# A change to a kernel

A Trainium2 kernel in Tile for eight cores. Each change is traced through the code before it is run; then its result is given, and at the end why.

## The inputs

From the reference program:

~~~python
kernel_name = 'mk_conv_attn_hybrid_d2_conv_nhwc96_acec33'
~~~

The reference program's inputs, by name, type and shape, before any split over the cores:

~~~text
x: bfloat16 [8, 64, 64, 96]
L0_conv_in_proj_w: bfloat16 [384, 96]
L0_conv_conv_w: bfloat16 [192, 1, 3, 3]
L0_conv_conv_b: bfloat16 [192]
L0_conv_x_proj_w: bfloat16 [4, 38, 192]
L0_conv_dt_proj_w: bfloat16 [4, 192, 6]
L0_conv_dt_proj_b: bfloat16 [4, 192]
L0_conv_A_logs: bfloat16 [768, 16]
L0_conv_Ds: bfloat16 [768]
L0_conv_ln_g: bfloat16 [192]
L0_conv_ln_b: bfloat16 [192]
L0_conv_out_proj_w: bfloat16 [96, 192]
L1_attn_Wqkv: bfloat16 [96, 288]
L1_attn_bqkv: bfloat16 [288]
L1_attn_Wff: bfloat16 [96, 96]
L1_attn_bff: bfloat16 [96]
L1_ffn_W1: bfloat16 [384, 96]
L1_ffn_b1: bfloat16 [384]
L1_ffn_W2: bfloat16 [96, 384]
L1_ffn_b2: bfloat16 [96]
~~~

## The kernel

This version passes the check below. Parts that the changes do not touch are left out, as marked.

~~~python
import concourse.bass as bass
from concourse import mybir
from concourse.masks import make_identity
BF = mybir.dt.bfloat16
F16 = mybir.dt.float16
F32 = mybir.dt.float32
U16 = mybir.dt.uint16
ACT = mybir.ActivationFunctionType
OP = mybir.AluOpType
AX = mybir.AxisListType
PSUM = bass.MemoryType.PSUM
DRAM = bass.MemoryType.DRAM
L = 4096
HL = 2048
D = 192
def input_shard_spec():
    return {"x": (("core_a", "core_b", "hbm"), None, None, None)}
def bc(ap, shape):
    return ap.to_broadcast(shape)
def kernel(tc, ins, outs):
    nc = tc.nc
    x_d = ins["x"][0].rearrange("h w c -> (h w) c")
    out_d = outs[0]
    from contextlib import ExitStack
    with ExitStack() as top:
        cst = top.enter_context(tc.tile_pool(name="cst", bufs=1))
        drm = top.enter_context(tc.tile_pool(name="drm", bufs=1, space=DRAM))
        main_stack = top.enter_context(ExitStack())
        identf = cst.tile([128, 128], F32, name="identf")
        make_identity(nc, identf[:])
        ident = cst.tile([128, 128], BF, name="ident")
        nc.vector.tensor_copy(ident[:], identf[:])
        sel = cst.tile([128, 16, 8, 16], BF, name="sel")
        nc.gpsimd.tensor_copy(
            sel[:], bc(ident[:].rearrange("p (g j) -> p g j", g=16).unsqueeze(3), [128, 16, 8, 16]))
        self_f = cst.tile([128, 8], F32, name="self_f")
        nc.vector.tensor_reduce(self_f[:], identf[:].rearrange("p (j n) -> p j n", n=16), axis=AX.X, op=OP.add)
        selY = cst.tile([128, 8], BF, name="selY")
        nc.vector.tensor_copy(selY[:], self_f[:])
        eighth = cst.tile([128, 128], BF, name="eighth")
        nc.vector.memset(eighth[:], 0.125)
        mhalf = cst.tile([128, 32], F32, name="mhalf")
        nc.vector.memset(mhalf[:], -0.5)
        acol = cst.tile([128, 96], F32, name="acol")
        alog = cst.tile([128, 96], BF, name="alog")
        dtb = cst.tile([128, 6], F32, name="dtb")
        wbcA = cst.tile([128, 2, 64], BF, name="wbcA")
        wbcB = cst.tile([128, 2, 64], BF, name="wbcB")
        wdA = cst.tile([128, 4, 128], BF, name="wdA")
        wdB = cst.tile([128, 4, 128], BF, name="wdB")
        wdA2 = cst.tile([128, 2, 128], BF, name="wdA2")
        wdB2 = cst.tile([128, 2, 128], BF, name="wdB2")
        for t in (wbcB, wdB, wdB2):
            nc.gpsimd.memset(t[:], 0.0)
        diagA = cst.tile([128, 128], BF, name="diagA")
        diagB = cst.tile([128, 64], BF, name="diagB")
        def quant(v):
            u = v.bitcast(U16)
            nc.vector.tensor_scalar(out=u, in0=u, scalar1=3221225472.0, scalar2=3221225472.0, op0=OP.add,
                                    op1=OP.subtract)
        idh = cst.tile([128, 128], F16, name="idh")
        nc.gpsimd.tensor_copy(idh[:], identf[:])
        wo1 = cst.tile([128, 96], BF, name="wo1")
        wo2 = cst.tile([128, 96], BF, name="wo2")
        nc.gpsimd.memset(wo2[:], 0.0)
        lgf = cst.tile([128, 4], F32, name="lgf")
        wq = cst.tile([97, 288], BF, name="wq")
        wff = cst.tile([96, 96], BF, name="wff")
        bff = cst.tile([1, 96], BF, name="bff")
        wqTb = cst.tile([96, 97], BF, name="wqTb")
        maskb = cst.tile([96, 96], BF, name="maskb")
        w1T = cst.tile([96, 384], F16, name="w1T")
        w2T = cst.tile([128, 3, 96], F16, name="w2T")
        b1q = cst.tile([128, 3], F32, name="b1q")
        b2q = cst.tile([128, 96], F16, name="b2q")
        wzT = cst.tile([96, 192], BF, name="wzT")
        y13D = drm.tile([L, D], BF, name="y13D")
        bcD = [drm.tile([64, L], BF, name=f"bcD{p}") for p in range(2)]
        xnD = drm.tile([96, L], BF, name="xnD")
        duD = [[drm.tile([128, L], BF, name=f"duD{p}{t}") for t in range(3)] for p in range(2)]
        big = main_stack.enter_context(tc.tile_pool(name="big", bufs=1))
        X13A = big.tile([128, 2, HL], BF, name="X13A", tag="xb0")
        X13B = big.tile([128, 2, HL], BF, name="X13B", tag="xb1")
        X02A = big.tile([128, 2, HL], BF, name="X02A")
        X02B = big.tile([128, 2, HL], BF, name="X02B")
        with tc.tile_pool(name="pro", bufs=1) as pro, tc.tile_pool(name="pps", bufs=1, space=PSUM) as pps:
            wzero = pro.tile([128, 512], BF, name="wzero")
            nc.vector.memset(wzero[:], 0.0)
            def warm(n):
                wp_ = pps.tile([128, 512], F32, name="warm", tag="cv", bufs=4)
                for _ in range(n):
                    nc.tensor.matmul(wp_[:], wzero[:, 0:128], wzero[:], start=True, stop=True)
            xl = pro.tile([128, 4, 8, 96], BF, name="xl")
# ... lines 94 to 96 left out
            winA = pro.tile([128, 96], BF, name="winA")
            winB = pro.tile([128, 96], BF, name="winB")
            wz1 = pro.tile([128, 96], BF, name="wz1")
            wz2 = pro.tile([64, 96], BF, name="wz2")
# ... lines 101 to 107 left out
            cwA = pro.tile([128, 9], BF, name="cwA")
            cwB = pro.tile([128, 9], BF, name="cwB")
# ... lines 110 to 113 left out
            cb16 = pro.tile([128, 2], BF, name="cb16")
# ... lines 115 to 117 left out
            cbf = pro.tile([128, 2], F32, name="cbf")
            nc.vector.tensor_copy(cbf[:], cb16[:])
            def prep_tail_weights():
                wo = pro.tile([96, D], BF, name="wo")
                nc.gpsimd.dma_start(out=wo[:], in_=ins["L0_conv_out_proj_w"][:, :])
                lgb = pro.tile([128, 4], BF, name="lgb")
# ... lines 124 to 128 left out
                p = pps.tile([128, 2, 96], BF, name="wtp", tag="tp", bufs=2)
# ... lines 130 to 137 left out
                qtp = pps.tile([96, 97], BF, name="qtp", tag="tp", bufs=2)
                nc.tensor.transpose(qtp[:], wq[:, 0:96], ident[0:97, 0:97])
                nc.vector.tensor_copy(wqTb[:], qtp[:])
                e6 = pro.tile([6, 6, 16], F32, name="e6")
                nc.vector.tensor_copy(e6[:], bc(identf[0:6, 0:6].unsqueeze(2), [6, 6, 16]))
                mkp = pps.tile([96, 96], F32, name="mkp", tag="tp", bufs=2)
# ... lines 144 to 146 left out
                w1 = pro.tile([128, 3, 96], BF, name="w1")
                nc.gpsimd.dma_start(out=w1[:], in_=ins["L1_ffn_W1"].rearrange("(a p) c -> p a c", p=128))
                w2 = pro.tile([96, 384], BF, name="w2")
                nc.gpsimd.dma_start(out=w2[:], in_=ins["L1_ffn_W2"][:, :])
                b1 = pro.tile([128, 3], BF, name="b1")
                nc.gpsimd.dma_start(out=b1[:], in_=ins["L1_ffn_b1"].rearrange("(a p) -> p a", p=128))
                b2 = pro.tile([128, 96], BF, name="b2")
                nc.gpsimd.dma_start(out=b2[:], in_=ins["L1_ffn_b2"].rearrange("(o d) -> o d", o=1).to_broadcast([128, 96]))
                b1h = pro.tile([128, 3], F16, name="b1h")
# ... lines 156 to 160 left out
                for a in range(3):
                    p = pps.tile([96, 128], BF, name="w1p", tag="tp", bufs=2)
                    nc.tensor.transpose(p[:], w1[:, a, :], ident[:])
                    nc.vector.tensor_copy(w1T[:, 128 * a:128 * a + 128], p[:])
                    p = pps.tile([128, 96], BF, name="w2p", tag="tp", bufs=2)
# ... lines 166 to 170 left out
            wt = pro.tile([96, 18, 128], BF, name="wt")
            for t, (w_, c_) in enumerate(((winA, cwA), (winB, cwB))):
                sc = pro.tile([128, 9, 96], BF, name="sc", tag="sc", bufs=2)
                nc.vector.tensor_tensor(out=sc[:], in0=bc(w_[:].unsqueeze(1), [128, 9, 96]),
                                        in1=bc(c_[:].unsqueeze(2), [128, 9, 96]), op=OP.mult)
                for q in range(3):
                    wp = pps.tile([96, 3, 128], BF, name="wp", tag="tp", bufs=2)
# ... lines 178 to 180 left out
            xp = pro.tile([96, 66, 66], BF, name="xp")
# ... lines 182 to 184 left out
            for q in range(4):
                for jg in range(2):
                    tp = pps.tile([96, 4, 128], BF, name="tp", tag="tp", bufs=2)
                    for j in range(4):
                        nc.tensor.transpose(tp[:, j, :], xl[:, q, 4 * jg + j, :], ident[:])
                    nc.scalar.copy(xpv[:, q, 4 * jg:4 * jg + 4], tp[:].rearrange("c j (h w) -> c j h w", w=8))
            warm(8)
            st = pro.tile([96, 8, 6], F32, name="st")
            for i in range(8):
                nc.vector.bn_stats(st[:, i, :], xp[:, 1 + 8 * i:9 + 8 * i, 1:65])
            mv = pro.tile([96, 2], F32, name="mv")
            nc.vector.bn_aggr(mv[:], st[:].rearrange("p a b -> p (a b)"))
            ms = pro.tile([96, 2], F32, name="ms")
# ... lines 198 to 200 left out
            e3 = pro.tile([32, 32, 3], F32, name="e3")
            nc.vector.tensor_copy(e3[:], bc(identf[0:32, 0:32].unsqueeze(2), [32, 32, 3]))
            gmp = pps.tile([96, 96], F32, name="gmp", tag="tp", bufs=2)
            e3f = e3[:].rearrange("p a b -> p (a b)")
            nc.tensor.matmul(gmp[:], e3f, e3f, start=True, stop=True)
            gm = pro.tile([96, 96], F32, name="gm")
            nc.vector.tensor_copy(gm[:], gmp[:])
            gsp = pps.tile([96, 2], F32, name="gsp", tag="tp", bufs=2)
            nc.tensor.matmul(gsp[:], gm[:], ms[:], start=True, stop=True)
            gs = pro.tile([96, 2], F32, name="gs")
            nc.vector.tensor_scalar(out=gs[:], in0=gsp[:], scalar1=1.0 / 3.0, scalar2=None, op0=OP.mult)
            warm(8)
            gv = pro.tile([96, 4], F32, name="gv")
# ... lines 214 to 220 left out
            zp = pps.tile([96, 192], BF, name="zp", tag="tp", bufs=2)
# ... lines 222 to 224 left out
            xn = pro.tile([96, 4, 8, 128], BF, name="xn")
# ... lines 226 to 229 left out
            def prep_scalars():
                al = pro.tile([96, 128], BF, name="al")
                nc.sync.dma_start(out=al[:], in_=ins["L0_conv_A_logs"].rearrange("(q j) n -> q (j n)", j=8))
                alp = pps.tile([128, 96], BF, name="alp", tag="tp", bufs=2)
# ... lines 234 to 236 left out
                dt16 = pro.tile([128, 6], BF, name="dt16")
# ... lines 238 to 243 left out
                ds16 = pro.tile([128, 8], BF, name="ds16")
# ... lines 245 to 247 left out
                dsum = pro.tile([128, 2], F32, name="dsum")
# ... lines 249 to 251 left out
            def prep_proj():
                rd = pro.tile([38, 4, 192], BF, name="rd")
                nc.gpsimd.memset(rd[:], 0.0)
                dtl = pro.tile([128, 4, 6], BF, name="dtl")
                dtl2 = pro.tile([64, 4, 6], BF, name="dtl2")
# ... lines 257 to 259 left out
                for k in range(4):
                    dp = pps.tile([6, 192], BF, name="dp", tag="tp", bufs=2)
# ... lines 262 to 264 left out
                xpw = pro.tile([38, 4, 256], BF, name="xpw")
# ... lines 266 to 268 left out
                for k in range(4):
                    ph, hi = (0, k // 2) if k % 2 == 1 else (1, k // 2)
                    for t in range(2):
                        wx = pps.tile([128, 224], F32, name="wx", tag="tp", bufs=2)
# ... lines 273 to 276 left out
                        if t == 0:
                            nc.vector.tensor_copy(wbcA[:, ph, 32 * hi:32 * hi + 32], wx[:, 0:32])
                            nc.scalar.copy(wdA[:, k, :], wx[:, 32:160])
                            nc.vector.tensor_copy(wdA2[:, ph, 64 * hi:64 * hi + 64], wx[:, 160:224])
                        else:
                            r = slice(64 * ph, 64 * ph + 64)
                            nc.vector.tensor_copy(wbcB[r, ph, 32 * hi:32 * hi + 32], wx[r, 0:32])
                            nc.scalar.copy(wdB[r, k, :], wx[r, 32:160])
                            nc.vector.tensor_copy(wdB2[r, ph, 64 * hi:64 * hi + 64], wx[r, 160:224])
            for hb in range(8):
# ... lines 287 to 291 left out
                for t, (xo, xs) in enumerate(((X02A, X13A), (X02B, X13B))):
                    cp = pps.tile([128, 512], F32, name="cp", tag="cv", bufs=4)
# ... lines 294 to 296 left out
                                         xp[:, 8 * hb + dy:8 * hb + dy + 8, dx:dx + 64],
                                         start=(tap == 0), stop=(tap == 8))
                    nc.scalar.activation(xo[:, :, 256 * hb:256 * hb + 256].rearrange("p e i -> p i e"),
                                         cp[:].rearrange("p (i e) -> p i e", e=2), ACT.Silu, bias=cbf[:, t:t + 1])
                    for e in range(2):
                        nc.vector.tensor_copy(
                            xs[:].rearrange("p f (v g t) -> p t f v g", g=2, t=32)[:, 4 * hb:4 * hb + 4, :, :, e],
                            xo[:, e, 256 * hb:256 * hb + 256].rearrange("p (q f v) -> p q f v", q=4, f=2))
        ws = top.enter_context(ExitStack())
        wk = ws.enter_context(tc.tile_pool(name="wk", bufs=1, reuse_waits="tile"))
        mps = ws.enter_context(tc.tile_pool(name="mps", bufs=1, space=PSUM, reuse_waits="tile"))
        def prep_a():
            nc.scalar.activation(acol[:], alog[:], ACT.Exp)
            nc.vector.tensor_scalar(out=acol[:], in0=acol[:], scalar1=-1.0, scalar2=None, op0=OP.mult)
        KS = ((1, 3), (0, 2))
        state = [dict(B=[None, None], C=[None, None], D=[None] * 3, T=[None, None]) for _ in range(2)]
        XS = ((X13A, X13B), (X02A, X02B))
        SLOT = {(0, "B", 0): "B0", (0, "B", 1): "B1", (0, "C", 0): "C0", (0, "C", 1): "C1",
                (1, "B", 0): "xb0", (1, "B", 1): "xb1", (1, "C", 0): "T0", (1, "C", 1): "C0",
                (0, "D", 0): "Dl0", (0, "D", 1): "Dl1", (0, "D", 2): "Dl2",
                (1, "D", 0): "Dl0", (1, "D", 1): "Dl1", (1, "D", 2): "B1",
                (0, "T", 0): "T0", (0, "T", 1): "T1", (1, "T", 0): "B0", (1, "T", 1): "T1"}
        def flat(t):
            return t[:].rearrange("p e i -> p (e i)")
        def array(ph, kind, i):
            if state[ph][kind][i] is None:
                state[ph][kind][i] = big.tile([128, L], BF, name=f"{kind}{ph}{i}", tag=SLOT[ph, kind, i])
            return state[ph][kind][i]
        def task_bc(ph, e, hh, eng, tag="tmp"):
            XAf, XBf = flat(XS[ph][0]), flat(XS[ph][1])
            c0 = HL * e + 1024 * hh
            hold = []
            def one():
                rp = mps.tile([128, 1024], F32, name="rp", tag="rep", bufs=2)
                for c in range(2):
                    q = slice(c0 + 512 * c, c0 + 512 * c + 512)
                    o = rp[0:64, 512 * c:512 * c + 512]
                    nc.tensor.matmul(o, wbcA[:, ph, :], XAf[:, q], start=True, stop=False)
                    nc.tensor.matmul(o, wbcB[:, ph, :], XBf[:, q], start=False, stop=True)
                t = wk.tile([128, 1024], BF, name="bct", tag=tag, bufs=2 if tag == "tmp" else 4)
                (nc.vector.tensor_copy if eng == "dve" else nc.scalar.copy)(t[0:64, :], rp[0:64, :])
                hold.append(t)
            def two():
                nc.sync.dma_start(out=bcD[ph][:, 2048 * hh + 1024 * e:2048 * hh + 1024 * e + 1024], in_=hold[0][0:64, :])
            return one, two
        def load_bc(ph, kind, i, e, hh):
            r0 = 32 * i + 16 * "BC".index(kind)
            c0 = HL * e + 1024 * hh
            dst = array(ph, kind, i)
            src = bcD[ph][r0:r0 + 16, 2048 * hh + 1024 * e:2048 * hh + 1024 * e + 1024]
            nc.sync.dma_start(out=dst[:, c0:c0 + 1024], in_=bc(src.unsqueeze(0), [8, 16, 1024]))
        def task_d(ph, t, e, hh, eng, tag="tmp"):
            XAf, XBf = flat(XS[ph][0]), flat(XS[ph][1])
            dl = array(ph, "D", t)
            if t < 2:
                k = KS[ph][t]
                w1, w2, bcol = wdA[:, k, :], wdB[:, k, :], k
            else:
                w1, w2, bcol = wdA2[:, ph, :], wdB2[:, ph, :], 4 + ph
            c0 = HL * e + 1024 * hh
            s = slice(c0, c0 + 1024)
            hold = []
            def one():
                rp = mps.tile([128, 1024], F32, name="rp", tag="rep", bufs=2)
                for c in range(2):
                    q = slice(c0 + 512 * c, c0 + 512 * c + 512)
                    o = rp[:, 512 * c:512 * c + 512]
                    nc.tensor.matmul(o, w1, XAf[:, q], start=True, stop=False)
                    nc.tensor.matmul(o, w2, XBf[:, q], start=False, stop=True)
                nc.scalar.activation(dl[:, s], rp[:], ACT.Softplus, bias=dtb[:, bcol:bcol + 1])
            def two():
                du = wk.tile([128, 1024], BF, name="dut", tag=tag, bufs=2 if tag == "tmp" else 4)
                eng.tensor_tensor(out=du[:], in0=dl[:, s], in1=(XAf if t < 2 else XBf)[:, s], op=OP.mult)
                hold.append(du)
            def three():
                nc.sync.dma_start(out=duD[ph][t][:, 2048 * hh + 1024 * e:2048 * hh + 1024 * e + 1024], in_=hold[0][:])
            return one, two, three
        def task_t(ph, which, e, c, eng):
            t = e if which == 0 else 2
            s = slice(HL * e + 512 * c, HL * e + 512 * c + 512)
            hold = []
            def one():
                tmp = wk.tile([128, 2, 512], BF, name="tt", tag="tmp", bufs=2)
                p0 = 2048 * (c // 2) + 1024 * e + 512 * (c % 2)
                nc.sync.dma_start(out=tmp[:, 0, :], in_=duD[ph][t][:, p0:p0 + 512])
                eng.tensor_tensor(out=tmp[:, 1, :], in0=state[ph]["B"][e][:, s], in1=state[ph]["C"][e][:, s], op=OP.mult)
                hold.append(tmp)
            def two():
                tmp = hold[0]
                dst = array(ph, "T", which)
                ps = mps.tile([128, 1024], F32, name="rp", tag="rep", bufs=2)
                nc.tensor.matmul(ps[:, 0:512], eighth[:], tmp[:, 1, :], start=True, stop=True)
                hold.extend((dst, ps))
            def three():
                tmp, dst, ps = hold
                nc.vector.tensor_tensor(out=dst[:, s], in0=ps[:, 0:512], in1=tmp[:, 0, :], op=OP.mult)
            return one, two, three
        ysbs = [big.tile([128, 32, D], BF, name="ysb13", tag="ysb"), None]
        y13h = [None, None]
        zT = [None, None]
        late = {}
        halves = []
        for ph in range(2):
            for gp in range(12):
                for d in range(2):
                    for gi in range(2):
                        for n_ in range(2):
                            halves.append(dict(ph=ph, g=2 * gp + gi, d=d, n=n_, hh=n_ if d == 0 else 1 - n_))
        N = len(halves)
        NP = N // 2
        def rep_exp(u, es, dst):
            g, d, o = u["g"], u["d"], 1024 * u["hh"]
            k = KS[u["ph"]][d]
            t, r = (d, g) if g < 16 else (2, (g - 16) + 8 * d)
            lhs = sel[:, r].rearrange("p j n -> p (j n)")
            Dv = state[u["ph"]]["D"][t][:].rearrange("p (e i) -> p e i", e=2)
            rp = mps.tile([128, 1024], F32, name="rp", tag="rep", bufs=2)
            for c in range(2):
                for q, e in enumerate(es):
                    nc.tensor.matmul(rp[:, 512 * c:512 * c + 512], lhs, Dv[:, e, o + 512 * c:o + 512 * c + 512],
                                     start=(q == 0), stop=(q == len(es) - 1))
            nc.scalar.activation(dst[:], rp[:], ACT.Exp, scale=acol[:, k * 24 + g:k * 24 + g + 1])
        def stage_du(h):
            u = halves[h]
            g, o = u["g"], 1024 * u["hh"]
            t = u["d"] if g < 16 else 2
            r = g if g < 16 else (g - 16) + 8 * u["d"]
            u["du"] = wk.tile([128, 2, 1024], BF, name="du", tag="du", bufs=3)
            nc.sync.dma_start(out=u["du"][:].rearrange("p e i -> p (e i)"),
                              in_=bc(duD[u["ph"]][t][8 * r:8 * r + 8, 2 * o:2 * o + 2048].unsqueeze(1), [8, 16, 2048]))
        def stage_a(h):
            u = halves[h]
            ph, g, d, hh = u["ph"], u["g"], u["d"], u["hh"]
            S = state[ph]
            o = 1024 * hh
            if "du" not in u:
                stage_du(h)
            du = u["du"]
            b = wk.tile([128, 2, 1024], BF, name="b", tag="b", bufs=4)
            Bv = S["B"][d][:].rearrange("p (e i) -> p e i", e=2)
            (nc.vector if h < 3 else nc.gpsimd).tensor_tensor(out=b[:], in0=du[:], in1=Bv[:, :, o:o + 1024], op=OP.mult)
            u["b"] = b
        def stage_as(h):
            u = halves[h]
            u["as_"] = wk.tile([128, 1024], BF, name="as_", tag="as", bufs=4)
            rep_exp(u, (1 - u["d"],), u["as_"])
        def stage_P(h):
            u = halves[h]
            u["P"] = wk.tile([128, 1024], BF, name="P", tag="P", bufs=4)
            rep_exp(u, (0, 1), u["P"])
        def stage_af(h):
            u = halves[h]
            u["af"] = wk.tile([128, 1024], BF, name="af", tag="af", bufs=4)
            rep_exp(u, (u["d"],), u["af"])
        def stage_m2(h):
            u = halves[h]
            m2 = wk.tile([128, 1024], BF, name="m2", tag="m2", bufs=2)
            nc.vector.tensor_tensor(out=m2[:], in0=u["as_"][:], in1=u["b"][:, u["d"]], op=OP.mult)
            u["m2"] = m2
        def stage_s(h):
            u = halves[h]
            sp = mps.tile([128, 1024], F32, name="sp", tag="sp", bufs=1)
            for c in range(2):
                q = slice(512 * c, 512 * c + 512)
                nc.tensor.matmul(sp[:, q], ident[:], u["b"][:, 1 - u["d"], q], start=True, stop=False)
                nc.tensor.matmul(sp[:, q], ident[:], u["m2"][:, q], start=False, stop=True)
            u["sp"] = sp
        def stage_scan(h):
            u = halves[h]
            d = u["d"]
            s = 1 - d
            X = u["X"] = wk.tile([128, 2, 1026], BF, name="X", tag="X", bufs=2)
            z = 0 if d == 0 else 1024
            if u["n"] == 0:
                nc.vector.memset(X[:, s, z:z + 1], 0.0)
                init = 0.0
            else:
                v = halves[h - 1]["X"]
                init = v[:, s, 1024 - z:1025 - z]
            u["init"] = init
            P, sp = u["P"], u["sp"]
            xo = X[:, s, 1 - d:1025 - d]
            if d == 0:
                nc.vector.tensor_tensor_scan(xo, P[:], sp[:], init, OP.mult, OP.add)
            else:
                nc.vector.tensor_tensor_scan(xo[:, ::-1], P[:, ::-1], sp[:, ::-1], init, OP.mult, OP.add)
        def stage_carry(h):
            u = halves[h]
            if u["n"]:
                s, z = 1 - u["d"], 1024 * u["d"]
                nc.scalar.copy(u["X"][:, s, z:z + 1], u["init"])
        cur = {}
        def stage_c(h):
            u = halves[h]
            f, X = u["d"], u["X"]
            nc.vector.tensor_tensor(out=X[:, f, 1 - f:1025 - f], in0=u["af"][:], in1=X[:, 1 - f, f:f + 1024], op=OP.mult)
        def stage_c2(h):
            u = halves[h]
            d, X, o = u["d"], u["X"], 1024 * u["hh"]
            hC = wk.tile([128, 2, 1024], BF, name="hC", tag="hC", bufs=2)
            Cv = state[u["ph"]]["C"][d][:].rearrange("p (e i) -> p e i", e=2)
            nc.vector.tensor_tensor(out=hC[:], in0=X[:, :, 1 - d:1025 - d], in1=Cv[:, :, o:o + 1024], op=OP.mult)
            u["hC"] = hC
        def rows(o, q, r):
            a = o + 512 * q + r
            return slice(a, a + 509, 4)
        def stage_y(h):
            u = halves[h]
            ph, g, d, hh, hC = u["ph"], u["g"], u["d"], u["hh"], u["hC"]
            S = state[ph]
            gi = g % 2
            if gi == 0 and d == 0 and u["n"] == 0:
                cur["yps"] = mps.tile([128, 2, 32, 8], F32, name="yps", tag="yps", bufs=2)
                cur["first"] = True
            yps = cur["yps"]
            for q in range(2):
                for r in range(4):
                    for e in range(2):
                        nc.tensor.matmul(yps[:, gi, 16 * hh + 8 * q + 2 * r + e, :], hC[:, e, rows(0, q, r)], selY[:],
                                         start=cur["first"], stop=False, skip_group_check=True)
                        cur["first"] = False
            last = d == 1 and u["n"] == 1 and gi == 1
            k = 4 * d + 2 * gi + u["n"]
            if g < 2:
                todo = [(a, b) for a in (g - 1, g) for b in range(32)] if last else []
            else:
                todo = [(g - gi + k // 4, b) for b in range(8 * (k % 4), 8 * (k % 4) + 8)]
            T = S["T"]
            for gg, j in todo:
                hq, q, r, e = j // 16, j // 8 % 2, j // 2 % 4, j % 2
                if g < 16:
                    tt, rt = T[0], ident[:, 8 * gg:8 * gg + 8]
                else:
                    c0 = 8 * (gg - 16) + 64 * e
                    tt, rt = T[1], ident[:, c0:c0 + 8]
                end = last and (gg, j) == todo[-1] and ph == 0
                nc.tensor.matmul(yps[:, gg % 2, j, :], tt[:, rows(HL * e + 1024 * hq, q, r)], rt, start=False,
                                 stop=end, skip_group_check=True)
                if ph == 1:
                    if g < 16:
                        xt, rt = X02A, diagA[:, 8 * gg:8 * gg + 8]
                    else:
                        xt, rt = X02B, diagB[:, 8 * (gg - 16):8 * (gg - 16) + 8]
                    nc.tensor.matmul(yps[:, gg % 2, j, :], xt[:, e, rows(1024 * hq, q, r)], rt, start=False,
                                     stop=False, skip_group_check=True)
            if last and ph == 1 and g == 1:
                late["finish"] = lambda: finish(ph, g, yps)
            elif last:
                finish(ph, g, yps)
        def finish(ph, g, yps):
            if True:
                if ph == 1:
                    for i in range(2):
                        nc.tensor.matmul(yps[:, :, 16 * i:16 * i + 16, :], ident[:],
                                         y13h[i][:, :, 8 * g - 8:8 * g + 8].rearrange("p j (g d) -> p g j d", g=2),
                                         start=False, stop=i == 1, skip_group_check=True)
                if ph == 1 and g == 1:
                    ysbs[1] = big.tile([128, 32, D], BF, name="ysb02", tag="ysb")
                nc.scalar.copy(ysbs[ph][:, :, 8 * g - 8:8 * g + 8].rearrange("p j (g d) -> p g j d", g=2), yps[:])
                if ph == 0 and g == 23:
                    nc.sync.dma_start(out=y13D[:].rearrange("(q p j) d -> p q (j d)", q=4, p=128),
                                      in_=ysbs[0][:].rearrange("p (q j) d -> p q (j d)", q=4))
        def load_y13(i, q, wh):
            if q == 0 and wh == 0:
                y13h[i] = big.tile([128, 16, D], BF, name=f"y13h{i}", tag=("C1", "Dl2")[i])
            yv = y13D[:].rearrange("(w j q h) d -> w q h j d", w=8, j=8, q=4)
            for w in range(4 * wh, 4 * wh + 4):
                nc.sync.dma_start(out=y13h[i][w:w + 121:8, 8 * q:8 * q + 8, :], in_=yv[w, 2 * i + q])
        def task_z(q):
            hold = []
            def one():
                if q == 0:
                    zT[0] = big.tile([128, L], BF, name="zTA", tag="Dl0")
                    zT[1] = big.tile([128, L], BF, name="zTB", tag="Dl1")
                xc = wk.tile([96, 1024], BF, name="xc", tag="tmp", bufs=2)
                nc.sync.dma_start(out=xc[:], in_=xnD[:, 1024 * q:1024 * q + 1024])
                hold.append(xc)
            def two():
                for zt, a in ((zT[0], 0), (zT[1], 64)):
                    rp = mps.tile([128, 1024], F32, name="rp", tag="rep", bufs=2)
                    for c in range(2):
                        nc.tensor.matmul(rp[:, 512 * c:512 * c + 512], wzT[:, a:a + 128],
                                         hold[0][:, 512 * c:512 * c + 512], start=True, stop=True)
                    nc.scalar.activation(zt[:, 1024 * q:1024 * q + 1024], rp[:], ACT.Silu)
            return one, two
        def load_x():
            late["x"] = big.tile([128, 4, 768], BF, name="xres", tag="B0")
            nc.sync.dma_start(out=late["x"][:], in_=x_d.rearrange("(q p j) c -> p q (j c)", q=4, p=128))
        plan, front = {}, {}
        def at(h, *fns):
            plan.setdefault(h, []).extend(fns)
        def pt(fn, *a):
            return lambda: fn(*a)
        def staged(h, gaps, fns):
            for fn, gap in zip(fns, gaps):
                if gap:
                    front.setdefault(h + gap, []).append(fn)
                else:
                    at(h, fn)
        order = ((0, 0), (1, 0), (0, 1), (1, 1))
        rorder = ((0, 1), (1, 1), (0, 0), (1, 0))
        pool, dve = nc.gpsimd, nc.vector
        def now(fns):
            for fn in fns:
                fn()
        for k in (0, 2):
            for e, hh in order[k:k + 2]:
                now(task_bc(0, e, hh, "dve", "P"))
            for e, hh in order[k:k + 2]:
                now(task_d(0, 0, e, hh, dve, "af"))
            for e, hh in order[k:k + 2]:
                load_bc(0, "B", 0, e, hh)
            stage_du(k // 2)
        for e, hh in rorder:
            now(task_d(0, 1, e, hh, dve, "P"))
        for e, hh in order[:2]:
            load_bc(0, "C", 0, e, hh)
        prep_a()
        for i, (e, hh) in enumerate(rorder):
            if i < 2:
                at(-2, pt(load_bc, 0, "C", 0, *order[2 + i]))
            at(-2 + i // 2, pt(load_bc, 0, "B", 1, e, hh))
            at(i // 2, pt(load_bc, 0, "C", 1, e, hh))
            staged(i, (0, 1, 1), task_t(0, 0, 0, i, dve))
            staged(min(4 + i, 6), (0, 1, 1), task_t(0, 0, 1, i, dve))
        for i, (e, hh) in enumerate(order):
            staged(12 + 4 * i, (0, 1, 2), task_d(0, 2, e, hh, pool))
        for i in range(8):
            staged(30 + 2 * i, (0, 1, 1), task_t(0, 1, i // 4, i % 4, pool))
        for i, (e, hh) in enumerate(order):
            staged(48 + 3 * i, (0, 1), task_bc(1, e, hh, "act"))
            at(60, pt(load_bc, 1, "B", 0, e, hh))
            at(61, pt(load_bc, 1, "B", 1, e, hh))
            at(67, pt(load_bc, 1, "C", 0, e, hh))
            staged(65 + 3 * i, (0, 1, 2), task_d(1, 0, e, hh, pool))
            staged(77 + 3 * i, (0, 1, 2), task_d(1, 1, *rorder[i], pool))
            at(NP - 3, pt(load_bc, 1, "C", 1, *rorder[i]))
            staged(NP - 6 + i, (0, 1, 1), task_t(1, 0, 0, i, pool))
            staged(NP + 1 + i, (0, 1, 1), task_t(1, 0, 1, i, pool))
            staged(NP + 14 + 4 * i, (0, 1, 2), task_d(1, 2, e, hh, pool))
            staged(NP + 68 + 4 * i, (0, 2), task_z(i))
        for i in range(8):
            staged(NP + 32 + 2 * i, (0, 1, 1), task_t(1, 1, i // 4, i % 4, pool))
            at(NP + 3 + i, pt(load_y13, i // 4, i // 2 % 2, i % 2))
        at(NP + 12, lambda: late["finish"]())
        at(NP + 67, load_x)
        ET = mybir.EngineType
        with tc.manual_schedule(engines={ET.PE, ET.Activation, ET.DVE, ET.Pool, ET.SP}):
            for h in range(-5, N + 2):
                if 0 <= h - 2 < N:
                    stage_y(h - 2)
                if 0 <= h < N:
                    stage_scan(h)
                if 0 <= h + 3 < N:
                    stage_P(h + 3)
                if 0 <= h + 1 < N:
                    stage_s(h + 1)
                if 0 <= h < N:
                    stage_carry(h)
                for fn in front.pop(h, []) + plan.pop(h, []):
                    fn()
                if h + 4 < N and h + 4 >= 0:
                    stage_a(h + 4)
                if 0 <= h + 2 < N:
                    stage_af(h + 2)
                if 0 <= h + 5 < N:
                    stage_as(h + 5)
                if 0 <= h - 1 < N:
                    stage_c(h - 1)
                if 0 <= h + 2 < N:
                    stage_m2(h + 2)
                if 0 <= h - 1 < N:
                    stage_c2(h - 1)
        assert not plan and not front
        ws.close()
        tl = top.enter_context(tc.tile_pool(name="tl", bufs=1, reuse_waits="tile"))
        tps = top.enter_context(tc.tile_pool(name="tps", bufs=1, space=PSUM, reuse_waits="tile"))
        J = 32
        y = ysbs[1]
        zTA, zTB, xres = zT[0], zT[1], late["x"]
        wqf = tl.tile([97, 288], F32, name="wqf")
        nc.gpsimd.tensor_copy(wqf[:], wq[:])
        wfff = tl.tile([96, 96], F32, name="wfff")
        nc.gpsimd.tensor_copy(wfff[:], wff[:])
        bfff = tl.tile([1, 96], F32, name="bfff")
        nc.gpsimd.tensor_copy(bfff[:], bff[:])
        wqT = tl.tile([96, 97], F32, name="wqT")
        nc.gpsimd.tensor_copy(wqT[:], wqTb[:])
        elast = tl.tile([1, 97], F32, name="elast")
        nc.gpsimd.memset(elast[:, 0:96], 0.0)
        nc.gpsimd.memset(elast[:, 96:97], 1.0)
        yn = tl.tile([128, J, D], BF, name="yn")
        t1h = [big.tile([128, 16, 96], F32, name=f"t1{i}", tag=("Dl2", "B1")[i]) for i in range(2)]
        def t1(j, n=4):
            return t1h[j // 16][:, j % 16:j % 16 + n, :]
        ygA = big.tile([128, J, 128], BF, name="ygA", tag="C0")
        ygB = big.tile([128, J, 128], BF, name="ygB", tag="C1")
        tn = big.tile([128, J, 98], F16, name="tn", tag="xb0")
        nc.gpsimd.memset(tn[:, :, 96:98], 1.0)
        tnT = big.tile([97, J, 128], F16, name="tnT", tag="xb1")
        x2 = big.tile([128, J, 96], F16, name="x2", tag="X02A")
        xqT = big.tile([96, J, 128], F16, name="xqT", tag="X02B")
        res = big.tile([128, 4, 768], BF, name="res", tag="T0")
        every = [tl.tile([128, 8, 768], BF, name=f"every{q}") for q in range(4)]
        def warm(n):
            p = tps.tile([128, 512], F32, name="warm", tag="warm")
            for _ in range(n):
                nc.tensor.matmul(p[:], ident[:], zTA[:, 0:512], start=True, stop=True)
        class Norm:
            def __init__(self, nm, n, eps):
                self.n, self.eps = n, eps
                self.st = tl.tile([128, J, 6], F32, name=nm + "st", tag="lnst", bufs=2)
                self.mu, self.rs, self.nb, self.df = (tl.tile([128, J], F32, name=nm + s, tag="ln" + s, bufs=2)
                                                      for s in ("mu", "rs", "nb", "df"))
            def bn(self, src, j0, n):
                for j in range(j0, j0 + n):
                    nc.vector.bn_stats(self.st[:, j, :], src(j))
            def math(self, q):
                st = self.st
                s = slice(8 * q, 8 * q + 8)
                mu, rs, df = self.mu[:, s], self.rs[:, s], self.df[:, s]
                nc.vector.tensor_tensor(out=df, in0=st[:, s, 1], in1=st[:, s, 4], op=OP.subtract)
                nc.vector.tensor_tensor(out=rs, in0=st[:, s, 2], in1=st[:, s, 5], op=OP.add)
                nc.vector.tensor_tensor(out=df, in0=df, in1=df, op=OP.mult)
                nc.vector.scalar_tensor_tensor(out=rs, in0=rs, scalar=4.0 / self.n, in1=df, op0=OP.mult, op1=OP.add)
                nc.vector.tensor_scalar(out=rs, in0=rs, scalar1=0.25, scalar2=self.eps, op0=OP.mult, op1=OP.add)
                nc.vector.tensor_tensor(out=mu, in0=st[:, s, 1], in1=st[:, s, 4], op=OP.add)
                nc.vector.tensor_scalar(out=mu, in0=mu, scalar1=0.5, scalar2=None, op0=OP.mult)
            def root(self, q):
                s = slice(8 * q, 8 * q + 8)
                nc.scalar.activation(self.rs[:, s], self.rs[:, s], ACT.Sqrt)
            def stats(self, src, q):
                self.bn(src, 8 * q, 8)
                self.math(q)
                self.root(q)
            def bias(self, q):
                s = slice(8 * q, 8 * q + 8)
                nc.vector.reciprocal(self.rs[:, s], self.rs[:, s])
                nc.vector.scalar_tensor_tensor(out=self.nb[:, s], in0=self.mu[:, s], scalar=-1.0, in1=self.rs[:, s],
                                               op0=OP.mult, op1=OP.mult)
            def apply(self, dst, src, j, act):
                if act:
                    nc.scalar.activation(dst, src, ACT.Identity, scale=self.rs[:, j:j + 1], bias=self.nb[:, j:j + 1])
                else:
                    nc.vector.tensor_scalar(out=dst, in0=src, scalar1=self.mu[:, j:j + 1], scalar2=self.rs[:, j:j + 1],
                                            op0=OP.subtract, op1=OP.mult)
        n0 = Norm("n0", 192.0, 1e-5)
        n1 = Norm("n1", 96.0, 1e-5)
        def gate(q):
# ... lines 746 to 749 left out
            for j4 in range(8 * q, 8 * q + 8, 4):
                pA = tps.tile([128, 4, 128], BF, name="pA", tag="tr", bufs=2)
                pB = tps.tile([128, 4, 128], BF, name="pB", tag="tr2", bufs=2)
# ... lines 753 to 761 left out
                po = tps.tile([128, 4, 96], F32, name="po", tag="po", bufs=2)
# ... lines 763 to 765 left out
                for j in range(4):
                    nc.tensor.matmul(po[:, j, :], ygA[:, j4 + j, :], wo1[:], start=False, stop=False, skip_group_check=True)
                    nc.tensor.matmul(po[:, j, :], ygB[:, j4 + j, :], wo2[:], start=False, stop=j == 3,
                                     skip_group_check=True)
                nc.scalar.copy(t1(j4), po[:])
        gps = tps.tile([97, 97], F32, name="gps", tag="gps")
        def gram(q):
            warm(3)
            n1.bias(q)
            for j in range(8 * q, 8 * q + 8):
                n1.apply(tn[:, j, 0:96], t1h[j // 16][:, j % 16, :], j, j % 2)
            for j4 in range(8 * q, 8 * q + 8, 4):
                pA = tps.tile([97, 4, 128], F16, name="pA2", tag="tr", bufs=2)
                for j in range(4):
                    nc.tensor.transpose(pA[:, j, :], tn[:, j4 + j, 0:97], idh[:])
                    nc.tensor.matmul(gps[:], tn[:, j4 + j, 0:97], tn[:, j4 + j, 0:97], start=(j4 + j == 0),
                                     stop=(j4 + j == J - 1))
                nc.scalar.copy(tnT[:, j4:j4 + 4, :], pA[:])
        y_of, t_of = (lambda j: y[:, j, :]), (lambda j: t1h[j // 16][:, j % 16, :])
        for i in range(7):
# ... lines 786 to 793 left out
        hqs = [big.tile([128, 3, 512], F16, name=f"hq{i}", tag=("T1", "B0")[i]) for i in range(2)]
        G = tl.tile([97, 97], F32, name="G")
        nc.vector.tensor_copy(G[:], gps[:])
        def small(lhsT, rhs, m, n, nm, mul=None, extra=None):
            p = tps.tile([m, n], F32, name=nm + "p", tag="po", bufs=2)
            nc.tensor.matmul(p[:], lhsT, rhs, start=True, stop=extra is None)
            if extra is not None:
                nc.tensor.matmul(p[:], extra[0], extra[1], start=False, stop=True)
            o = tl.tile([m, n], F32, name=nm)
            if mul is None:
                nc.vector.tensor_copy(o[:], p[:])
            else:
                nc.vector.tensor_tensor(out=o[:], in0=p[:], in1=mul, op=OP.mult)
            return o
        T2 = small(G[:], wqf[:, 96:192], 97, 96, "T2")
        KVT = small(wqf[:, 192:288], T2[:], 96, 96, "KVT", mul=maskb[:])
        M1 = small(KVT[:], wfff[:], 96, 96, "M1")
        Mf = small(wqT[:], M1[:], 97, 96, "Mf", extra=(elast[:], bfff[:]))
        M = tl.tile([97, 96], BF, name="M")
        Ml = tl.tile([97, 96], BF, name="Ml")
# ... lines 814 to 816 left out
        def attend(g):
            po = tps.tile([128, 4, 96], F32, name="po2", tag="po", bufs=2)
            for j in range(4):
                nc.tensor.matmul(po[:, j, :], tnT[:, 4 * g + j, :], M[:], start=True, stop=False)
                nc.tensor.matmul(po[:, j, :], tnT[:, 4 * g + j, :], Ml[:], start=False, stop=True)
            nc.vector.tensor_tensor(out=t1(4 * g), in0=po[:], in1=t1(4 * g), op=OP.add)
            n2.bn(t_of, 4 * g, 4)
        G8 = 8
        hpb = {}
        def ffn_in(u):
            if u % 2 == 0:
                n2.bias(u // 2)
            for j in range(4 * u, 4 * u + 4):
                n2.apply(x2[:, j, :], t1h[j // 16][:, j % 16, :], j, j % 2)
            quant(x2[:, 4 * u:4 * u + 4, :])
        def ffn_t(u):
            pA = tps.tile([96, 4, 128], F16, name="pA3", tag="tr", bufs=2)
            for j in range(4):
                nc.tensor.transpose(pA[:, j, :], x2[:, 4 * u + j, :], idh[:])
            nc.scalar.copy(xqT[:, 4 * u:4 * u + 4, :], pA[:])
        def ffn_h(u):
            hq = hqs[u % 2]
            for a in range(3):
                hp = tps.tile([128, 512], F32, name="hp", tag="tr2", bufs=2)
                nc.tensor.matmul(hp[:], w1T[:, 128 * a:128 * a + 128],
                                 xqT[:, 4 * u:4 * u + 4, :].rearrange("p j l -> p (j l)"), start=True, stop=True)
                nc.scalar.copy(hq[:, a, :], hp[:])
                nc.vector.tensor_scalar(out=hq[:, a, :], in0=hq[:, a, :], scalar1=b1q[:, a:a + 1], scalar2=0.0,
                                        op0=OP.add, op1=OP.max)
            quant(hq[:])
        def ffn_o(u):
            hq = hqs[u % 2]
            po = tps.tile([128, 4, 96], F32, name="po3", tag="po", bufs=2)
            for j in range(4):
                for a in range(3):
                    nc.tensor.matmul(po[:, j, :], hq[:, a, 128 * j:128 * j + 128], w2T[:, a, :],
                                     start=(a == 0), stop=(a == 2))
            yh = tl.tile([128, 4, 96], F16, name="yh", tag="yh", bufs=2)
            nc.scalar.copy(yh[:], po[:])
            nc.gpsimd.tensor_tensor(out=yh[:], in0=yh[:], in1=bc(b2q[:].unsqueeze(1), [128, 4, 96]), op=OP.add)
            nc.gpsimd.tensor_tensor(out=res[:, u // 2, 384 * (u % 2):384 * (u % 2) + 384].rearrange("p (j c) -> p j c", j=4),
                                    in0=t1(4 * u), in1=yh[:], op=OP.add)
        ov = out_d.rearrange("r h w c -> r (h w) c").rearrange("r (q p j) c -> q p r (j c)", q=4, p=128)
        with tc.collective(replica_groups=[list(range(8))], shared_outs=[e[:] for e in every], sems=4) as cc:
            def send(q):
                cc.remote_dma_broadcast_einops(every[q][:], res[:, q, :], remote_sem=cc.sems[q],
                                               repeat="R p f -> S p R f")
            def receive(q):
                cc.wait_inc(cc.sems[q], 16, acquire=[every[q][:]])
                nc.sync.dma_start(out=ov[q, :, 0:4], in_=every[q][:, 0:4])
                nc.sync.dma_start(out=ov[q, :, 4:8], in_=every[q][:, 4:8])
# ... lines 868 to 898 left out
~~~

## The check

Each version is built for the chip and then run in the instruction-level simulator with its race detector on. The run must end, and the outputs must be finite and agree with the reference within bounds. A version can fail by a data race, a semaphore race, a deadlock, NaN or inf, wrong values, a read of memory that it has not written, or a refusal by the build. The simulator fills memory that was never written with NaN and refuses most reads of bytes that still belong to an earlier tile. Tile gives a tile its slot at its first write; tiles of one tag take their slots in the order in which the code first writes them, while other ready work may be reordered; a deadlock over slots is found when the kernel is built.

## Change 1, to the kernel above

~~~diff
--- before.py
+++ after.py
@@ -371,6 +371,7 @@
             def three():
                 nc.sync.dma_start(out=duD[ph][t][:, 2048 * hh + 1024 * e:2048 * hh + 1024 * e + 1024], in_=hold[0][:])
             return one, two, three
+        mid = []
         def task_t(ph, which, e, c, eng):
             t = e if which == 0 else 2
             s = slice(HL * e + 512 * c, HL * e + 512 * c + 512)
@@ -387,10 +388,11 @@
                 ps = mps.tile([128, 1024], F32, name="rp", tag="rep", bufs=2)
                 nc.tensor.matmul(ps[:, 0:512], eighth[:], tmp[:, 1, :], start=True, stop=True)
                 hold.extend((dst, ps))
+                mid.append(three)
             def three():
                 tmp, dst, ps = hold
                 nc.vector.tensor_tensor(out=dst[:, s], in0=ps[:, 0:512], in1=tmp[:, 0, :], op=OP.mult)
-            return one, two, three
+            return one, two
         ysbs = [big.tile([128, 32, D], BF, name="ysb13", tag="ysb"), None]
         y13h = [None, None]
         zT = [None, None]
@@ -484,7 +486,7 @@
             u = halves[h]
             if u["n"]:
                 s, z = 1 - u["d"], 1024 * u["d"]
-                nc.scalar.copy(u["X"][:, s, z:z + 1], u["init"])
+                nc.vector.tensor_copy(u["X"][:, s, z:z + 1], u["init"])
         cur = {}
         def stage_c(h):
             u = halves[h]
@@ -617,12 +619,12 @@
                 at(-2, pt(load_bc, 0, "C", 0, *order[2 + i]))
             at(-2 + i // 2, pt(load_bc, 0, "B", 1, e, hh))
             at(i // 2, pt(load_bc, 0, "C", 1, e, hh))
-            staged(i, (0, 1, 1), task_t(0, 0, 0, i, dve))
-            staged(min(4 + i, 6), (0, 1, 1), task_t(0, 0, 1, i, dve))
+            staged(i, (0, 1), task_t(0, 0, 0, i, dve))
+            staged(min(4 + i, 6), (0, 1), task_t(0, 0, 1, i, dve))
         for i, (e, hh) in enumerate(order):
             staged(12 + 4 * i, (0, 1, 2), task_d(0, 2, e, hh, pool))
         for i in range(8):
-            staged(30 + 2 * i, (0, 1, 1), task_t(0, 1, i // 4, i % 4, pool))
+            staged(30 + 2 * i, (0, 1), task_t(0, 1, i // 4, i % 4, pool))
         for i, (e, hh) in enumerate(order):
             staged(48 + 3 * i, (0, 1), task_bc(1, e, hh, "act"))
             at(60, pt(load_bc, 1, "B", 0, e, hh))
@@ -631,12 +633,12 @@
             staged(65 + 3 * i, (0, 1, 2), task_d(1, 0, e, hh, pool))
             staged(77 + 3 * i, (0, 1, 2), task_d(1, 1, *rorder[i], pool))
             at(NP - 3, pt(load_bc, 1, "C", 1, *rorder[i]))
-            staged(NP - 6 + i, (0, 1, 1), task_t(1, 0, 0, i, pool))
-            staged(NP + 1 + i, (0, 1, 1), task_t(1, 0, 1, i, pool))
+            staged(NP - 6 + i, (0, 1), task_t(1, 0, 0, i, pool))
+            staged(NP + 1 + i, (0, 1), task_t(1, 0, 1, i, pool))
             staged(NP + 14 + 4 * i, (0, 1, 2), task_d(1, 2, e, hh, pool))
             staged(NP + 68 + 4 * i, (0, 2), task_z(i))
         for i in range(8):
-            staged(NP + 32 + 2 * i, (0, 1, 1), task_t(1, 1, i // 4, i % 4, pool))
+            staged(NP + 32 + 2 * i, (0, 1), task_t(1, 1, i // 4, i % 4, pool))
             at(NP + 3 + i, pt(load_y13, i // 4, i // 2 % 2, i % 2))
         at(NP + 12, lambda: late["finish"]())
         at(NP + 67, load_x)
@@ -665,6 +667,8 @@
                     stage_c(h - 1)
                 if 0 <= h + 2 < N:
                     stage_m2(h + 2)
+                while mid:
+                    mid.pop(0)()
                 if 0 <= h - 1 < N:
                     stage_c2(h - 1)
         assert not plan and not front
~~~

### Trace

1. The hunks, in order.
 - `mid = []`: a Python list, no memory.
 - `task_t`: `two` gains `mid.append(three)`; the return is now `one, two`. Touches when `three` is issued: DVE, reading `ps` (PSUM tag "rep", bufs=2) and `tmp` (tag "tmp", bufs=2), writing `dst[:, s]`.
 - `stage_carry`: `nc.scalar.copy` becomes `nc.vector.tensor_copy` on one column of `X` (tag "X", bufs=2).
 - The `staged(...)` calls for `task_t`: gap tuples shrink from `(0, 1, 1)` to `(0, 1)`.
 - Main loop: `while mid: mid.pop(0)()` after `stage_m2`, before `stage_c2`.

2. The Python closure. `two` names `three`, which is defined after it in `task_t`. `two` only runs from `front`, long after `task_t` has returned, so the cell is bound. `zip(fns, gaps)` now pairs two with two. The list is emptied in every trip, and no prologue `now(...)` call uses `task_t`, so no `three` is lost.

3. The carry. `nc.vector.tensor_copy(u["X"][:, s, z:z + 1], u["init"])` copies bf16 SBUF to bf16 SBUF, legal on DVE. `init` is `halves[h - 1]["X"][:, s, 1024 - z:1025 - z]`. For d=0, z=0: the source is column 1024, written by the scan of h-1 over `1:1025`; the destination is column 0, outside the scan's output of this half. For d=1: source column 0, destination 1024, and that scan writes 0:1024. The reader is `stage_c(h)`, issued in trip h+1 on DVE. The Trainium skill warns that DVE program order does not make a same-engine read-after-write safe; Tile tracks that dependency through the tile accesses and emits the semaphore. Only the engine changes, with DVE issuing it after `stage_scan(h)`. This closes.

4. The PSUM slots. Question: with `three` later, can tag "rep" (two slots) stall for ever? In an ordinary trip, say h=1: `stage_P(4)` takes one `rp`, `two` takes the next, and `stage_af(3)` and `stage_as(6)` then need one each while `two` holds its own. At most, PE waits there for `three`. On DVE the instructions ahead of `three` are `stage_scan(1)`, the carry, `stage_c(0)` and `stage_m2(3)`. `stage_m2(3)` reads `as_` of half 3, made at trip -2, and `b` of half 3, made at trip -1; `stage_c(0)` reads `af` of half 0, made at trip -2. None needs the blocked PE instruction, so DVE reaches `three` and PE goes on.

5. The same with two `two`s in one trip. `staged(min(4 + i, 6), ...)` gives start trips 4, 5, 6, 6, so trip 7 runs `two` for i=2 and for i=3. Both "rep" slots are then held until the drain. `stage_af(9)` waits on PE for the first `three`. DVE ahead of it: `stage_scan(7)`, the carry, `stage_c(6)` (`af` from trip 4) and `stage_m2(9)` (`as_` from trip 4). This too can advance; the PSUM tag does not form a cycle by itself.

6. The SBUF tag "tmp", two slots. Question: does a `one` need a slot that a later `three` has to free? `one` writes `tmp[:, 0, :]` by a DMA on SP and `tmp[:, 1, :]` by `eng.tensor_tensor`. The prologue uses tags "P" and "af", and the next `task_d` with "tmp" starts at trip 12, so up to trip 7 only `task_t` uses it. Name A0..A3 the tiles of `task_t(0, 0, 0, i, dve)` and B0..B3 those of `task_t(0, 0, 1, i, dve)`. `one` runs at trips: A0 0, A1 1, A2 2, A3 3, B0 4, B1 5, B2 6, B3 6. With two slots: A0 s0, A1 s1, A2 s0, A3 s1, B0 s0, B1 s1, B2 s0, B3 s1.

7. First trips. At trip 1: front runs `two`(A0), plan runs `one`(A1) in s1, and the drain runs `three`(A0). At trip 2: `two`(A1), then `one`(A2) in s0, already freed by trip 1's drain. Trips 3, 4 and 5 go the same way: each new tile takes the slot that the previous trip's drain freed. At trip 5, `two`(B0) runs, `one`(B1) takes s1 (A3 drained at trip 4), and the drain runs `three`(B0), freeing s0.

8. Trip 6. `front.pop(6)` holds `two`(B1), which appends `three`(B1) to `mid`. `plan.pop(6)` holds `one`(B2) and then `one`(B3). `one`(B2) takes s0, free. `one`(B3) needs s1, which B1 still holds: `three`(B1) reads `tmp[:, 0, :]` of B1, and it is only issued at `while mid`, later in trip 6. Before the change `front[6]` held `two`, `three` for B1, so `three` stood ahead of `one`(B3).

9. Does anything let DVE reach `three`(B1)? `eng` here is `dve`, from `staged(min(4 + i, 6), (0, 1), task_t(0, 0, 1, i, dve))`. So `one`(B3)'s `eng.tensor_tensor(out=tmp[:, 1, :], ...)` is a DVE instruction, writing the tile whose slot is not free. The order on DVE in trip 6 is: scan, carry, product of B2, product of B3, `stage_c(5)`, `stage_m2(8)`, `three`(B1). The region is `tc.manual_schedule(engines={ET.PE, ET.Activation, ET.DVE, ET.Pool, ET.SP})`, which lists DVE among the engines ordered by hand, and the skill gives VectorE's queue as strict FIFO. The B3 product waits for s1; s1 waits for `three`(B1); `three`(B1) stands behind the B3 product on the same queue. That is a cycle. The DMA of B3 on SP, the tile's first write, waits for the same slot and frees nothing.

10. The remaining places. The Pool tasks `30 + 2 * i` are two trips apart: one tile at a time. `NP - 6 + i` and `NP + 1 + i` start one per trip, so each needs only a slot drained a trip earlier. `NP + 32 + 2 * i` is again spaced by two. There `one` runs on Pool and `three` on DVE, so the crossing of step 9 does not arise. The single collision is trip 6, where the `min` puts two starts together.

11. Weighing. The carry, the closure and the PSUM tag close. The "tmp" tag in trip 6 has three live tiles (B1, B2, B3) for two slots, with the releasing DVE instruction placed behind the DVE instruction that waits for the release. It depends on no timing, only on the issue order in the code. The forecast is a deadlock over slots, which would be found when the kernel is built, before values or races come into question.

Verdict before the run: it deadlocks (chance of passing: 4 in 100).

### Result

The version deadlocked.

~~~text
concourse.bass_interp.DeadlockException: Deadlock detected!
Tile tt_1300 (needed by I-1301, InstDMACopy from kernel.py::382) is waiting for a slot of tag 'tmp' of pool 'wk' (bufs=2); all of that tag's slots are held by tt_1241, tt_1297.
If the tiles on a line above must be live at the same time, raise bufs= for their tag or give some of them another tag.
Core 0, ins I-1304, InstDMACopy from kernel.py::427 deadlocked waiting for instruction I-1301, InstDMACopy from kernel.py::382 to start in instruction I-1304
Core 0, ins I-1306, InstTensorTensor from kernel.py::439 deadlocked waiting for instruction I-1304, InstDMACopy from kernel.py::427 to complete in instruction I-1306
Core 0, ins I-1317, InstTensorTensor from kernel.py::494 deadlocked waiting for instruction I-1302, InstTensorTensor from kernel.py::383 to start in instruction I-1317
Core 0, ins I-1319, InstTensorTensor from kernel.py::456 deadlocked waiting for instruction I-1317, InstTensorTensor from kernel.py::494 to start in instruction I-1319
Core 0, ins I-1320, InstTensorTensor from kernel.py::394 deadlocked waiting for instruction I-1319, InstTensorTensor from kernel.py::456 to start in instruction I-1320
Core 0, ins I-1322, InstTensorTensor from kernel.py::500 deadlocked waiting for instruction I-1317, InstTensorTensor from kernel.py::494 to complete in instruction I-1322
Core 0, ins I-1322, InstTensorTensor from kernel.py::500 deadlocked waiting for instruction I-1320, InstTensorTensor from kernel.py::394 to start in instruction I-1322
Core 0, ins I-1323, InstMatmult from kernel.py::517 deadlocked waiting for instruction I-1322, InstTensorTensor from kernel.py::500 to complete in instruction I-1323
Core 0, ins I-1324, InstMatmult from kernel.py::517 deadlocked waiting for instruction I-1322, InstTensorTensor from kernel.py::500 to complete in instruction I-1324
Core 0, ins I-1324, InstMatmult from kernel.py::517
~~~

## Trying a fix

Steps 8 and 9 found it: `tt_1300` is B3's tile, `tt_1241` is B1's and `tt_1297` is B2's. I-1301 (line 382) is B3's DMA, I-1302 (line 383) its DVE product, and I-1320 (line 394) is `three` of B1, queued behind it. The message is cut after I-1324.

~~~diff
--- before.py
+++ after.py
@@ -621,5 +621,5 @@
             at(i // 2, pt(load_bc, 0, "C", 1, e, hh))
             staged(i, (0, 1), task_t(0, 0, 0, i, dve))
-            staged(min(4 + i, 6), (0, 1), task_t(0, 0, 1, i, dve))
+            staged(4 + i, (0, 1), task_t(0, 0, 1, i, dve))
         for i, (e, hh) in enumerate(order):
             staged(12 + 4 * i, (0, 1, 2), task_d(0, 2, e, hh, pool))
~~~

B3 now starts in trip 7, after trip 6's drain has issued `three` of B1, so two "tmp" slots suffice. Its `three` comes in trip 8, still ahead of `stage_y(7)` in trip 9, the first reader of T[0]. Each trip then holds at most one `ps` of "rep", and "tmp" is next used at trip 12. The late drain and the DVE carry stay. The remaining risk is a later cycle over "rep" that this deadlock hid; recounting the other trips shows none. Chance of passing: 90 in 100.

The patched version passed the check.

The pass confirms that with `4 + i` no slot cycle or race is left under the check; it was not run on a chip. The patch cures the fault. It gives up the double start in trip 6: B3 starts one trip later and its `three` moves from trip 7 to 8. No other printed place needs mending. In the forecast, "next used at trip 12" is false: `task_d` creates its "tmp" tile in `two`, at trip 13.

## Why change 1 failed

The rule is that a slot is free only after its tile's last reader; it comes from the message and the code. Before the change the gaps `(0, 1, 1)` put `three` in `front.pop(6)`, ahead of `plan.pop(6)`, so the slot's release stood before the last `one` in spite of the same `min`.

On a chip. The build stops while the instructions are being ordered, so no program exists and nothing reaches a chip.

The trace in hindsight. The forecast was right. Step 8 decided it, with step 9 closing the cycle.

Step 4 is false: "the instructions ahead of `three` are `stage_scan(1)`, the carry, `stage_c(0)` and `stage_m2(3)`" omits the product of A1, which `one` issues on DVE in trip 1.

Step 9 is false: "scan, carry, product of B2" counts a carry in trip 6, but half 6 has n = 0, so `stage_carry` issues nothing there.

Neither changes the cycle. The message fits B1 and B2 holding the slots and B3 waiting, though it names the tiles only by number. The patched version settles that the "rep" holding of step 4, the carry on VectorE and the Pool tasks of step 10 stand under this check. It does not test step 5: with `4 + i` no trip runs two `two`s, so both "rep" slots are never held for the drain at once.

To carry over. When the step that releases a pool slot is moved later within a hand-ordered trip, count the tiles of that tag live in every trip, above all where a `min` puts two starts together, and see whether the release now stands behind an instruction that needs the slot, on its own engine or through a chain of waits over other engines.
